# A change to a kernel

A Trainium2 kernel in raw Bass. Each change is traced through the code before it is run; then its result is given, and at the end why.

## The inputs

From the reference program:

~~~python
kernel_name = 'mk_decoder_postln_d2_seqx_r4_4b9cbd'
~~~

The reference program's inputs, by name, type and shape:

~~~text
x: float32 [8, 256, 256]
ctx_768: float32 [8, 77, 192]
L0_attn_Wq: float32 [256, 256]
L0_attn_Wk: float32 [256, 256]
L0_attn_Wv: float32 [256, 512]
L0_attn_Wg: float32 [256, 512]
L0_attn_gk_w1: float32 [256, 16]
L0_attn_gk_w2: float32 [16, 256]
L0_attn_gk_b2: float32 [256]
L0_attn_g_norm_w: float32 [128]
L0_attn_Wo: float32 [512, 256]
L0_xattn_Wq: float32 [256, 256]
L0_xattn_bq: float32 [256]
L0_xattn_Wkv: float32 [512, 192]
L0_xattn_bkv: float32 [512]
L0_xattn_Wo: float32 [256, 256]
L0_xattn_bo: float32 [256]
L0_ffn_Wg: float32 [256, 8]
L0_ffn_W1: float32 [8, 256, 512]
L0_ffn_W2: float32 [8, 256, 512]
L0_ffn_W3: float32 [8, 512, 256]
L1_attn_Wq: float32 [256, 256]
L1_attn_bq: float32 [256]
L1_attn_Wk: float32 [256, 256]
L1_attn_bk: float32 [256]
L1_attn_Wv: float32 [256, 256]
L1_attn_bv: float32 [256]
L1_attn_Wo: float32 [256, 256]
L1_attn_bo: float32 [256]
L1_xattn_Wq: float32 [256, 256]
L1_xattn_bq: float32 [256]
L1_xattn_Wk: float32 [192, 256]
L1_xattn_bk: float32 [256]
L1_xattn_Wv: float32 [192, 256]
L1_xattn_bv: float32 [256]
L1_xattn_Wo: float32 [256, 256]
L1_xattn_bo: float32 [256]
L1_ffn_gate_w: float32 [8, 256]
L1_ffn_w1: float32 [8, 256, 256]
L1_ffn_b1: float32 [8, 256]
L1_ffn_w2: float32 [8, 256, 256]
L1_ffn_b2: float32 [8, 256]
~~~

## The kernel

This version passes the check below. Parts that the changes do not touch are left out, as marked.

~~~python
from contextlib import ExitStack
import numpy as np
import concourse.bass as bass
from concourse import mybir
F32 = mybir.dt.float32
F32R = mybir.dt.float32r
I32 = mybir.dt.int32
BF16 = mybir.dt.bfloat16
ALU = mybir.AluOpType
ACT = mybir.ActivationFunctionType
AX = mybir.AxisListType
P = 128
B, L, D = 8, 256, 256
NT = L // P
KC = D // P
TILES = B * NT
PAIRS = B // 2
M, DC = 77, 192
# ... lines 19 to 23 left out
H, DH = 16, 16
HC = P // (2 * DH)
QC = H // HC
# ... lines 27 to 32 left out
CAP = int(1.25 * B * L / E)
assert CAP <= SLOTS1
TRASH = E * SLOTS1
ROWS = max(TILES0 * P, TRASH + 2 * B * L)
# ... lines 37 to 39 left out
BIG = 1e30
class Attn:
    def __init__(self, name, prefix, before, selfattn, clip):
        self.name, self.selfattn, self.clip = name, selfattn, clip
        self.prefix, self.pairs_before = prefix, before
        self.keys = P if selfattn else M
# ... lines 46 to 51 stand in the diff
        self.units_at_once = 4 // self.unit_heads
        self.PT_units = 2 * self.units_at_once
class Both:
    def __init__(self, steps):
        self.steps = steps
def in_turn(stages):
    for stage in stages:
        if isinstance(stage, Both):
# ... lines 60 to 66 left out
def build_program(nc, dram, out, rows_in, rows_out):
    with ExitStack() as ctx:
# ... lines 69 to 71 left out
        def S(name):
            if name not in sems:
                sems[name] = ctx.enter_context(nc.semaphore(name))
            return sems[name]
        ident = sb("ident", [P, P])
        causal = sb("causal", [P, 3, P])
        rowmask = sb("rowmask", [P, HC])
        lowrow = sb("lowrow", [P, 2])
        headrow = sb("headrow", [3 * H, H, P], BF16)
        identb = sb("identb", [P, P], BF16)
        winmask = sb("winmask", [P, 2, P], BF16)
        tiebreak = sb("tiebreak", [P, TILES, E])
        onemat = sb("onemat", [P, P])
        ones = sb("ones", [P, L])
# ... lines 86 to 96 left out
        always = {"ident": ident, "causal": causal, "rowmask": rowmask, "lowrow": lowrow, "headrow": headrow, "identb": identb,
                  "winmask": winmask, "tiebreak": tiebreak, "r0": r0, "r1": r1, "scan_reset": scan_reset, "tile_start": tile_start, "tile_no": tile_no, "base1": base1, "trash": trash}
# ... lines 99 to 119 left out
        def view(t, off, dims, rows=P):
            v = t[0:rows, off:off + int(np.prod(dims))]
# ... lines 122 to 133 left out
        def attn_items(n):
            return [(f"{n}_{w}", (KC, 2 * D)) for w in ("wq", "wk")] + [(f"{n}_{w}", (KC, D)) for w in ("wv", "wo")] + \
                   [(f"{n}_{w}", (QC,)) for w in ("bq", "bk")] + [(f"{n}_{w}", (D,)) for w in ("bv", "bo")]
        w0 = place(wreg, 0, WREG, [("a_wq", (KC, D)), ("a_wk", (KC, D)), ("a_wv", (KC, VD)), ("a_wg", (KC, VD)),
                                   ("a_w1", (KC, LOWRANK)), ("a_w2", (D,)), ("a_b2", (KC,)), ("a_gn", (GDV,)),
                                   ("a_wo", (VC, D))] + attn_items("x0"))
        w1 = place(wreg, 0, WREG, attn_items("s1") + attn_items("x1"))
        W = w0 | w1
        W["a_w2"] = W["a_w2"][0:LOWRANK, :]
# ... lines 143 to 145 left out
        bufs = []
        for p in range(2):
            o = p * (COMMON + REGION)
            b = place(arena, o, o + COMMON, [
                ("xT", (KC, L)), ("xtok", (NT, D)), ("ctxT", (2, M + 1)), ("xA", (NT, D)), ("xB", (NT, D)),
                ("xinT", (KC, L)), ("xb", (NT, D)), ("res", (NT, D)), ("xo", (NT, D)), ("xoT", (KC, L)),
                ("f", (KC,)), ("fx", (KC,)), ("ms", (8,)), ("rms", (8,)), ("st0", (6,)), ("st1", (6,)),
                ("mv", (NT, 2)), ("var", (NT,)), ("rstd", (NT,)), ("nm", (NT, H)), ("rec", (NT, H)),
                ("nmb", (NT * 3 * H // 2,)), ("nmr", (2 * NT * H,)), ("nmTf", (L // 2,))])
            o += COMMON
            b |= place(arena, o, o + REGION, [
                ("v", (NT, VD)), ("gw", (NT, VD)), ("th", (NT, VD)), ("zb", (KC, L)), ("la", (KC, L)),
                ("gl", (KC, L)), ("G", (KC, L)), ("qd", (KC, L)), ("kd", (KC, L)), ("qx", (KC, P)), ("g1", (L,)),
                ("AT", (GH * 3, P))])
            b |= place(arena, o + 3072, o + REGION, [("Eq", (KC, L)), ("Ek", (KC, L)), ("Dd", (KC, L))])
            b |= place(arena, o + 2048, o + REGION, [("sq", (NT, VD)), ("y", (NT, VD)), ("yT", (NT, VD))])
            b |= place(arena, o, o + REGION, [
                ("parts", (3 * QC * 2 * L,)), ("va", (NT, H, 2 * DH)), ("PT", (8, 2 * L)), ("OT", (4, L))])
            parts = nc.alloc_sbuf_tensor_at(f"sb_parts{p}", [P, 3 * QC * 2 * L], F32R, offset=arena_at + 4 * o)
            b |= place(parts, 0, 3 * QC * 2 * L, [("qh", (QC, L)), ("ql", (QC, L)), ("KB", (QC, HC, L))])
            b["KBm"] = view(parts, 2 * QC * L, (QC, HC, M))
            b |= place(arena, o + 3 * QC * 2 * L + 1024, o + REGION, [("qf", (QC, L)), ("kl", (QC, L)), ("kh", (QC, L)), ("kp", (QC, L))])
            b |= place(arena, o, o + 1024, [("onT", (KC, L)), ("on", (NT, D))])
            b["g1"] = b["g1"][0:LOWRANK, :]
            b["yg"] = view(arena, p * (COMMON + REGION), (2, NT, D))
            b["nmb"] = b["nmb"].bitcast(BF16).rearrange("p (t a h) -> p t a h", t=NT, a=3)
# ... lines 172 to 184 left out
        ps = ctx.enter_context(nc.psum_tensor("ps", [P, 8, 512], F32))
        def bank(p, n, k=1):
            return ps[:, 4 * p + n, :] if k == 1 else ps[:, 4 * p + n:4 * p + n + k, :]
        def halves(ap):
            return ap.rearrange("p (a b) -> p a b", a=2)
# ... lines 190 to 192 left out
        def load_weight(eng, n, signal):
            src = dram[n]
            dst = W.get(n, always.get(n))
            if n[-2:] in ("bv", "bo") or n == "a_gn":
                src = src.broadcast_to([P, src.shape[1]])
            if n in ("x0_wk", "x0_wv", "x1_wk", "x1_wv"):
                eng.dma_start(dst[:, 0, :], src[0:P, :]).then_inc(S(signal), 16)
                eng.dma_start(dst[0:DC - P, 1, :], src[P:DC, :]).then_inc(S(signal), 16)
            else:
                eng.dma_start(dst, src).then_inc(S(signal), 16)
# ... lines 203 to 206 left out
        def _(sp):
            def loads(b1, p, first):
                bf = bufs[p]
                if first:
                    sp.dma_start(bf.xT, dram["xT"][b1, :, :, :].rearrange("a k p t -> (a p) k t")).then_inc(S(f"a_in{p}"), 16)
                    sp.dma_start(bf.xtok, dram["x"][b1, :, :, :].rearrange("a t p d -> (a p) t d")).then_inc(S(f"a_in{p}"), 16)
                name = f"a_in{p}" if first else f"c_in{p}"
                sp.dma_start(bf.ctxT[:, 0, 0:M], dram["ctxT"][b1, 0:P, :].rearrange("a c m -> (a c) m")).then_inc(S(name), 16)
                sp.dma_start(bf.ctxT[0:DC - P, 1, 0:M], dram["ctxT"][b1, P:DC, :].rearrange("a c m -> (a c) m")).then_inc(S(name), 16)
            for p in range(2):
                loads(bass.ds(p, 1), p, True)
            for n in ("a_wv", "a_wg", "a_wq", "a_wk", "a_w1"):
                sp.dma_start(W[n], dram[n]).then_inc(S("a_weights"), 16)
# ... lines 220 to 301 left out
        def _(act):
            for n in always:
                load_weight(act, n, "a_weights")
            for n in ("a_w2", "a_b2", "a_gn", "a_wo"):
                load_weight(act, n, "a_weights")
            for n in x0_names:
                load_weight(act, n, "a_weights")
            nc.scalar.preload_act_table_set("natural_log_exp_and_others")
            def attn_stages(c, i):
# ... lines 311 to 317 stand in the diff
                        for k in range(QC):
                            ins = nc.scalar.activation(dst[:, k, :], bank(p, 2 + k // 2)[:, k % 2 * L:(k % 2 + 1) * L], ACT.Identity,
                                                       bias=W[f"{wn}_bq"][:, k:k + 1], scale=QSCALE)
# ... lines 321 to 327 stand in the diff
                            act.wait_ge(S(f"{n}_ST"), 2 * c.units * i + 2 * u + p + 1)
                            nc.scalar.activation(bufs[p].PT[0:c.keys, u % c.PT_units, :], bank(p, u % 2)[0:c.keys, :],
                                                 ACT.Exp).then_inc(S(f"{n}_PT"), 1)
                def heads(p):
                    act.wait_ge(S(f"{n}_OT_done"), 2 * i + p + 1)
                    nc.scalar.activation(bufs[p].OT, bank(p, 2, 2), ACT.Copy).then_inc(S(f"{n}_OT"), 1)
                def onT(p):
                    act.wait_ge(S(f"{n}_onT_done"), 2 * i + p + 1)
                    nc.scalar.activation(bufs[p].onT, halves(bank(p, 2)), ACT.Copy).then_inc(S(f"{n}_onT"), 1)
                return [xinT, q, shift, Both(probs), heads, onT]
            def outT(i):
                def stage(p):
                    act.wait_ge(S("xoT_done"), 2 * i + p + 1)
                    nc.scalar.activation(bufs[p].xoT, halves(bank(p, 2)), ACT.Copy).then_inc(S("xoT"), 1)
                return [stage]
            def gla_stages(i):
                def v(p):
                    act.wait_ge(S("a_v"), 2 * i + p + 1)
                    nc.scalar.activation(bufs[p].v, bank(p, 2, 2), ACT.Copy).then_inc(S("a_vs"), 1)
# ... lines 347 to 349 left out
                def lowrank(p):
                    act.wait_ge(S("a_g1_done"), 2 * i + p + 1)
                    nc.scalar.activation(bufs[p].g1, bank(p, 2)[0:LOWRANK, 0:L], ACT.Copy).then_inc(S("a_g1"), 1)
# ... lines 353 to 371 left out
                def yT(p):
                    act.wait_ge(S("a_yT_done"), 2 * i + p + 1)
                    nc.scalar.activation(bufs[p].yT, bank(p, 2, 2), ACT.Copy).then_inc(S("a_yT"), 1)
                return [lowrank, softplus, v, decay, gate, square, yT]
# ... lines 376 to 384 left out
            def tile0(j, p):
# ... lines 386 to 389 left out
                nc.scalar.activation(b.hT, chunks128(bank(p, 2)), ACT.Copy).then_inc(S("t_hT"), 1)
# ... lines 391 to 407 left out
        def _(dve):
# ... lines 409 to 415 left out
            def scale_bias(names, signal):
                for k, n in enumerate(names):
                    ins = v.tensor_scalar(W[n], W[n], QSCALE, None, ALU.mult)
# ... lines 419 to 421 left out
            v.tensor_scalar(W["a_gn"], W["a_gn"], 0.5, None, ALU.mult).then_inc(S("rescaled"), 1)
            def layernorm(n, p, i, src, dst):
# ... lines 424 to 426 left out
                v.bn_stats(b.st0, src[:, 0, :])
                v.bn_stats(b.st1, src[:, 1, :]).then_inc(S(f"{n}_stats"), 1)
# ... lines 429 to 432 left out
            def normalise(n, p, i, src, dst):
                b = bufs[p]
                dve.wait_ge(S(f"{n}_rstd"), 2 * i + p + 1)
                for t in range(NT):
                    ins = v.tensor_scalar(dst[:, t, :], src[:, t, :], b.mv[:, t, 0:1], b.rstd[:, t:t + 1],
                                          ALU.subtract, ALU.mult)
                ins.then_inc(S(f"{n}_out"), 1)
            def attn_stages(c, loop, xout):
                n, wn, i = c.prefix, c.name, loop + c.pairs_before
                def keys(p):
                    b, w = bufs[p], 2 * i + p + 1
                    dve.wait_ge(S(f"{n}_kv"), 4 * i + p + 1)
                    kp = bank(p, 0, 2).rearrange("p a b -> p (a b)")[:, 0:QC * c.nk].rearrange("p (a b) -> p a b", a=QC)
                    kl, kh, parts = b.kl[:, :, 0:c.nk], b.kh[:, :, 0:c.nk], b.kp[:, :, 0:c.nk]
                    v.tensor_tensor(kh.bitcast(F32R), kp, W[f"{wn}_bk"].unsqueeze(2).broadcast_to([P, QC, c.nk]), ALU.add)
                    for k in range(QC):
                        ins = v.tensor_scalar(kl[:, k, :], kp[:, k, :], W[f"{wn}_bk"][:, k:k + 1], lowrow[:, 0:1], ALU.add, ALU.mult)
                    ins.then_inc(S(f"{n}_kT"), 1)
                    dve.wait_ge(S(f"{n}_kT"), 2 * w - 1)
                    v.scalar_tensor_tensor(out=parts.bitcast(F32R), in0=kh, scalar=lowrow[:, 1:2], in1=kl,
                                           op0=ALU.mult, op1=ALU.add).then_inc(S(f"{n}_kT"), 1)
                def values(p):
                    b, w = bufs[p], 2 * i + p + 1
                    dve.wait_ge(S(f"{n}_kv"), 4 * i + 2 + p + 1)
                    bv = W[f"{wn}_bv"].rearrange("p (h d) -> p h d", h=H)
                    for t in range(c.key_tiles):
                        vp = halves(bank(p, 2))[:, t, :] if c.selfattn else bank(p, 1)[:, 0:D]
                        v.tensor_tensor(b.va[0:c.keys, t, :, 0:DH], vp.rearrange("p (h d) -> p h d", h=H)[0:c.keys],
                                        bv[0:c.keys], ALU.add)
# ... lines 462 to 468 stand in the diff
                    per = c.rounds // NT
                    hr = 2 * c.bank_heads
                    for r in range(c.rounds):
                        t, g = r // per, r % per
                        dve.wait_ge(S(f"{n}_S"), c.rounds * (2 * i + p) + r + 1)
                        src = bank(p, 2 * (r % 2), 2)[:, :, 0:c.bank_heads * c.nk].rearrange("p a (h k) -> p a h k", k=c.nk)
                        v.tensor_reduce(b.nm[:, t, g * hr:(g + 1) * hr].rearrange("p (a h) -> p a h", a=2), src,
                                        axis=AX.X, op=ALU.max, negate=True).then_inc(S(f"{n}_Smax"), 1)
                    dve.wait_ge(S(f"{n}_Smax"), c.rounds * w)
                    steps = 4 * (2 * i + p)
                    if c.clip:
# ... lines 480 to 484 left out
                    v.tensor_copy(b.nmb[:, :, 0, :], b.nmr[:, 0]).then_inc(S(f"{n}_nm"), 1)
                    dve.wait_ge(S(f"{n}_nm"), steps + 2)
                    v.tensor_tensor(b.nmr[:, 1], b.nmr[:, 0], b.nmb[:, :, 0, :], ALU.subtract).then_inc(S(f"{n}_nm"), 1)
                    dve.wait_ge(S(f"{n}_nm"), steps + 3)
                    v.tensor_copy(b.nmb[:, :, 1, :], b.nmr[:, 1]).then_inc(S(f"{n}_nm"), 1)
                    dve.wait_ge(S(f"{n}_nm"), steps + 4)
                    v.tensor_tensor(b.nmb[:, :, 2, :], b.nmr[:, 1], b.nmb[:, :, 1, :], ALU.subtract).then_inc(S(f"{n}_nmb"), 1)
                def clip():
                    for u in range(c.units):
                        for p in range(2):
                            dve.wait_ge(S(f"{n}_ST0"), 2 * c.units * loop + 2 * u + p + 1)
                            sc = bank(p, u % 2)[0:c.keys, :]
                            v.tensor_scalar(sc, sc, CLAMP, -CLAMP, ALU.min, ALU.max).then_inc(S(f"{n}_clip"), 1)
                def norm(p):
# ... lines 499 to 503 left out
                    v.tensor_tensor(b.on.rearrange("p t (h x) -> p t h x", h=H), o[:, :, :, 0:DH],
                                    b.rec.unsqueeze(3).broadcast_to([P, NT, H, DH]), ALU.mult).then_inc(S(f"{n}_on"), 1)
                def residual(p):
                    b, w = bufs[p], 2 * i + p + 1
                    dve.wait_ge(S(f"{n}_wo"), w)
                    dve.wait_ge(S(f"{n}_xb"), w)
                    v.tensor_tensor(b.res, halves(bank(p, 3)), b.xb, ALU.add).then_inc(S(f"{n}_res"), 1)
# ... lines 511 to 517 stand in the diff
                    v.tensor_copy(logits[:, bass.ds(tile + 2 * p, NT), :],
                                  bank(p, 3)[:, 0:NT * E].rearrange("p (t e) -> p t e", t=NT)).then_inc(S("logits"), 1)
                return [stage]
            def gla_stages(i):
                def gate(p):
                    b, w = bufs[p], 2 * i + p + 1
                    dve.wait_ge(S("a_th"), w)
                    v.scalar_tensor_tensor(out=b.gw, in0=b.th, scalar=1.0, in1=bank(p, 2, 2), op0=ALU.add,
                                           op1=ALU.mult).then_inc(S("a_gate"), 1)
                def zbias(p):
                    b, w = bufs[p], 2 * i + p + 1
                    dve.wait_ge(S("a_z"), w)
                    for k in range(KC):
                        ins = v.tensor_scalar(b.zb[:, k, :], bank(p, 3)[:, k * L:(k + 1) * L], W["a_b2"][:, k:k + 1], None, ALU.add)
                    ins.then_inc(S("a_zb"), 1)
                def sums(p):
# ... lines 534 to 538 left out
                    for k in range(KC):
                        ins = v.tensor_tensor_scan(b.G[:, k, :], ones[:, :], b.gl[:, k, :], 0.0, ALU.mult, ALU.add)
# ... lines 541 to 547 left out
                def scaled(p):
# ... lines 549 to 551 left out
                    v.scalar_tensor_tensor(out=b.qd, in0=halves(bank(p, 0)), scalar=GDK ** -0.5, in1=b.Eq,
                                           op0=ALU.mult, op1=ALU.mult).then_inc(S("a_qd"), 1)
                    v.tensor_tensor(b.kd, halves(bank(p, 1)), b.Ek, ALU.mult)
                    dve.wait_ge(S("a_qd"), w)
                    for k in range(KC):
                        ins = v.tensor_scalar(b.qx[:, k, :], b.qd[:, k, P:L], b.fx[:, k:k + 1], None, ALU.mult)
# ... lines 558 to 564 left out
                def gated(p):
                    b, w = bufs[p], 2 * i + p + 1
                    dve.wait_ge(S("a_sq"), w)
                    v.tensor_reduce(b.ms, b.sq.rearrange("p t (h d) -> p (t h) d", h=GH), axis=AX.X, op=ALU.add).then_inc(S("a_ms"), 1)
                    dve.wait_ge(S("a_gatew"), w)
                    v.tensor_tensor(b.y, bank(p, 0, 2), b.gw, ALU.mult).then_inc(S("a_y"), 1)
# ... lines 571 to 577 stand in the diff
                return [zbias, sums, scaled, gate, mask, gated, residual, final]
            with dve.Fori(0, PAIRS) as i:
                in_turn(gla_stages(i) + attn_stages(X0, i, lambda b: b.xo) + outlogits(i, 4 * i))
            chain = [0]
            def link(ins):
                chain[0] += 1
# ... lines 584 to 587 left out
            def router(nth, over_all):
                dve.wait_ge(S("logits"), 2 + B * nth)
                src = logits[:, :, :]
                for k in range(2):
                    link(v.tensor_reduce(top[:, 2 * k, :], src, axis=AX.X, op=ALU.max))
                    link(v.tensor_tensor(rt[:, :, :], src, wide(2 * k), ALU.is_equal))
# ... lines 594 to 596 left out
                    if k == 0:
                        link(v.scalar_tensor_tensor(out=masked[:, :, :], in0=hot[:, 0], scalar=-BIG, in1=logits[:, :, :],
                                                    op0=ALU.mult, op1=ALU.add))
                        src = masked[:, :, :]
                v.tensor_tensor(top[:, 4, :], top[:, 2, :], top[:, 0, :], ALU.subtract)
                v.tensor_tensor(rt[:, :, :], logits[:, :, :], wide(0), ALU.subtract).then_inc(S("top2"), 1)
                link(v.tensor_tensor(masked[:, :, :], hot[:, 0], hot[:, 1], ALU.add))
                v.memset(tick[:, :], 0.0).then_inc(S("chosen"), 1)
                dve.wait_ge(S("exp2"), nth)
                if over_all:
                    link(v.tensor_reduce(top[:, 6, :], rt[:, :, :], axis=AX.X, op=ALU.add))
                else:
                    link(v.tensor_scalar(top[:, 6, :], top[:, 5, :], 1.0, None, ALU.add))
# ... lines 610 to 615 left out
            def choose(dst, values):
                for k in range(2):
                    link(v.tensor_tensor(part[:, :, :], by_expert(hot[:, k]), values, ALU.mult))
                    link(v.tensor_reduce(dst[:, k, :], part[:, :, :].rearrange("p e t -> p t e"), axis=AX.X, op=ALU.add))
            def ranks(nth):
# ... lines 621 to 623 left out
                link(v.tensor_tensor_scan(part[:, :, :].rearrange("p e t -> p (e t)"), scan_reset[:, :],
                                          rank[:, :, :].rearrange("p e t -> p (e t)"), 0.0, ALU.mult, ALU.add))
                v.tensor_copy(cnt[:, 0, :], part[:, :, TILES - 1])
                link(v.tensor_tensor(rank[:, :, :], part[:, :, :], rank[:, :, :], ALU.subtract))
                link(v.tensor_tensor(rank[:, :, :], rank[:, :, :], by_expert(before.rearrange("p (t e) -> p t e", e=E)), ALU.add))
                link(v.tensor_tensor(rank[:, :, :], rank[:, :, :], by_expert(masked[:, :, :]), ALU.subtract))
            def dispatch0():
                link(v.tensor_tensor(part[:, :, :], over_tiles(cnt[:, 0, :]),
                                     tile_start[:, :].unsqueeze(1).broadcast_to([P, E, TILES]), ALU.is_gt))
                link(v.tensor_reduce(cnt[:, 1, :], part[:, :, :], axis=AX.X, op=ALU.add))
                link(v.tensor_tensor_scan(cnt[:, 2, :], ones[:, 0:E], cnt[:, 1, :], 0.0, ALU.mult, ALU.add))
                link(v.tensor_tensor(cnt[:, 3, :], cnt[:, 2, :], cnt[:, 1, :], ALU.subtract))
                link(v.tensor_scalar(cnt[:, 3, :], cnt[:, 3, :], float(P), None, ALU.mult))
                link(v.tensor_tensor(rank[:, :, :], rank[:, :, :], over_tiles(cnt[:, 3, :]), ALU.add))
# ... lines 638 to 642 left out
                link(v.tensor_reduce(owner[:, :], owned[:, :, :], axis=AX.X, op=ALU.add))
                link(v.tensor_scalar(owner[:, :], owner[:, :], float(E - 1), None, ALU.min))
                v.tensor_copy(owner_i[:, :], owner[:, :]).then_inc(S("dispatched"), 1)
            def dispatch1():
                link(v.tensor_scalar(cnt[:, 1, :], cnt[:, 0, :], float(CAP), None, ALU.is_le))
                link(v.tensor_tensor(rank[:, :, :], rank[:, :, :], over_tiles(base1[:, :]), ALU.add))
# ... lines 649 to 654 left out
                link(v.tensor_tensor(two, two, trash[:, :, :], ALU.add))
# ... lines 656 to 670 left out
            def outputs0(j, p, h, first=False):
                dve.wait_ge(S("t_y"), j + 1)
                if not first:
# ... lines 674 to 693 left out
            def mixed(i, ph, xout, first=False):
                def stats(p):
# ... lines 696 to 699 left out
                    for k in range(2):
                        for t in range(NT):
                            tile = 4 * i + 2 * p + t
                            before = xres[:, bass.ds(tile, 1), :].rearrange("p a d -> p (a d)") if k == 0 else b.res[:, t, :]
                            ins = v.scalar_tensor_tensor(out=b.res[:, t, :], in0=bufs[p].yg[:, k, t, :],
                                                         scalar=wts[:, k, bass.ds(tile, 1)], in1=before,
                                                         op0=ALU.mult, op1=ALU.add)
                        ins.then_inc(S("mixed" if k == 0 else "a_res"), 1)
                        if k == 0:
                            dve.wait_ge(S("mixed"), B * (ph - 1) + 2 * i + p + 1)
                    layernorm("a", p, i + ph * PAIRS, b.res, None)
                def final(p):
                    if ph == 2 and not first:
                        dve.wait_ge(S(f"stored{p}"), 16 * i)
                    normalise("a", p, i + ph * PAIRS, bufs[p].res, xout(bufs[p]))
                return [stats, final]
# ... lines 716 to 724 left out
            def outputs1(e, p, h, first=False):
                dve.wait_ge(S("e_y"), e + 1)
                if not first:
                    dve.wait_ge(S(f"e_out{p}"), 16 * h)
                b = experts1[p]
                v.tensor_tensor(b.y, ps[:, 4 + 2 * p:6 + 2 * p, :].rearrange("p a (t d) -> p (a t) d", d=D)[:, 0:ST1, :],
                                b.b2.unsqueeze(1).broadcast_to([P, ST1, D]), ALU.add).then_inc(S("e_ys"), 1)
# ... lines 732 to 746 left out
        def _(pool):
# ... lines 748 to 751 left out
            def rstd(n, p, i):
                b, w = bufs[p], 2 * i + p + 1
                pool.wait_ge(S(f"{n}_mv"), w)
                g.tensor_tensor(b.var, b.mv[:, :, 1], eps[:, 0:NT], ALU.add).then_inc(S(f"{n}_var"), 1)
                pool.wait_ge(S(f"{n}_var"), w)
                g.tensor_tensor(b.rstd, b.var, neghalf[:, 0:NT], ALU.pow).then_inc(S(f"{n}_rstd"), 1)
            def attn_stages(c, loop, before, xin):
                n, wn, i = c.prefix, c.name, loop + c.pairs_before
                def xb(p):
                    b = bufs[p]
                    pool.wait_ge(S(f"{before[0]}_out"), before[1] + 2 * loop + p + 1)
                    g.tensor_tensor(b.xb, xin(b), W[f"{wn}_bo"].unsqueeze(1).broadcast_to([P, NT, D]), ALU.add).then_inc(S(f"{n}_xb"), 1)
                def headkeys(p):
                    b, w = bufs[p], 2 * i + p + 1
                    pool.wait_ge(S(f"{n}_kT"), 2 * w)
                    kb = b.KB if c.selfattn else b.KBm
# ... lines 768 to 774 stand in the diff
                    pool.wait_ge(S("x_out"), first + 2 * i + p + 1)
                    g.tensor_copy(xres[:, bass.ds(4 * i + 2 * p, NT), :], bufs[p].xo).then_inc(S("store"), 1)
                return [stage]
            def scatter(nth):
                pool.wait_ge(S("dispatched"), 2 * nth - 1)
                pool.wait_ge(S("cleared"), 16)
# ... lines 781 to 785 left out
            def gather(i, ph):
                def stage(p):
                    w = B * (ph - 1) + 2 * i + p + 1
                    if not (ph == 1 and type(i) is int and i == 0):
                        pool.wait_ge(S("a_res"), B * ph + 2 * i + p - 1)
                    g.tensor_copy(gidx[:, p, :, :], gath[:, :, bass.ds(4 * i + 2 * p, NT)]).then_inc(S("gidx"), 1)
                    pool.wait_ge(S("gidx"), w)
                    g.tensor_tensor(ptick[:, :], eps[:, 0:1], eps[:, 0:1], ALU.add)
# ... lines 794 to 799 left out
            def gla_stages(i):
                def gate(p):
# ... lines 802 to 804 left out
                    g.tensor_tensor(gw, gw, W["a_gn"].unsqueeze(1).broadcast_to([P, NT * GH, GDV]), ALU.mult).then_inc(S("a_gatew"), 1)
                def rms(p):
                    b, w = bufs[p], 2 * i + p + 1
                    pool.wait_ge(S("a_ms"), w)
                    g.tensor_tensor(b.ms, b.ms, eps[:, :], ALU.add).then_inc(S("a_msv"), 1)
# ... lines 810 to 824 left out
            def second(i, last=False):
                stages = [lambda p: rstd("a", p, i + PAIRS)]
                if not last:
# ... lines 828 to 844 left out
        def _(pe):
            mm, tr = nc.tensor.matmul, nc.tensor.transpose
            def attn_stages(c, loop, before, xin, inputs):
                n, wn, i = c.prefix, c.name, loop + c.pairs_before
                def turn(p):
                    b = bufs[p]
# ... lines 851 to 875 stand in the diff
                        pe.wait_ge(S(f"{n}_qh"), w)
                    for t in range(c.key_tiles):
                        for k in range(KC):
                            if c.selfattn:
                                ins = mm(bank(p, 2)[:, t * D:(t + 1) * D], b.xinT[:, k, t * P:(t + 1) * P], W[f"{wn}_wv"][:, k, :],
                                         start=(k == 0), stop=(k == KC - 1))
                            else:
                                rows = (P, DC - P)[k]
                                ins = mm(bank(p, 1)[0:M, 0:D], b.ctxT[0:rows, k, 0:M], W[f"{wn}_wv"][0:rows, k, :],
                                         start=(k == 0), stop=(k == KC - 1))
                    ins.then_inc(S(f"{n}_kv"), 1)
                def scores(p):
                    b, w = bufs[p], 2 * i + p + 1
# ... lines 889 to 898 stand in the diff
                            h = (2 * g + j) * c.bank_heads
                            k, hh = h // HC, h % HC
                            dst = bank(p, 2 * (r % 2) + j)
                            ins = mm(dst[:, 0:c.bank_heads * c.nk], b.qh[:, k, t * P:(t + 1) * P],
                                     kb[:, k, hh:hh + c.bank_heads, :].rearrange("p h k -> p (h k)"),
                                     start=True, stop=not c.selfattn)
                            if c.selfattn:
                                for a in range(c.bank_heads):
                                    ins = mm(dst[:, a * L + (1 - t) * P:a * L + (2 - t) * P], identb[:, :], winmask[:, t, :],
                                             start=False, stop=(a == c.bank_heads - 1))
                        ins.then_inc(S(f"{n}_S"), 1)
                def shift(p):
# ... lines 911 to 943 stand in the diff
                        b = bufs[p]
                        pe.wait_ge(S(f"{n}_PT"), 2 * c.units * i + 2 * (u0 + c.units_at_once - 1) + p + 1)
                        for kt in range(c.key_tiles):
                            for j in range(4):
                                h = u0 * c.unit_heads + j
                                u, gg = h // c.unit_heads, h // 4
                                half = kt if c.selfattn else h % 2
                                ins = mm(bank(p, 2 + gg // 2)[32 * j:32 * j + 32, (gg % 2) * L:(gg % 2 + 1) * L],
# ... lines 952 to 973 stand in the diff
                    for t in range(NT):
                        for gg in range(4):
                            ins = tr(bank(p, t)[:, gg * P:(gg + 1) * P], b.OT[:, gg, t * P:(t + 1) * P], ident[:, :])
                    ins.then_inc(S(f"{n}_O"), 1)
                def turn_out(p):
                    b, w = bufs[p], 2 * i + p + 1
                    pe.wait_ge(S(f"{n}_on"), w)
                    for k in range(KC):
                        for t in range(NT):
                            ins = tr(bank(p, 2)[:, k * L + t * P:k * L + (t + 1) * P], b.on[:, t, k * P:(k + 1) * P], ident[:, :])
                    ins.then_inc(S(f"{n}_onT_done"), 1)
                def project_out(p):
                    b, w = bufs[p], 2 * i + p + 1
                    pe.wait_ge(S(f"{n}_onT"), w)
                    for t in range(NT):
                        for k in range(KC):
# ... lines 990 to 996 stand in the diff
                    pe.wait_ge(S("x_out"), first + w)
                    for k in range(KC):
                        for t in range(NT):
                            ins = tr(bank(p, 2)[:, k * L + t * P:k * L + (t + 1) * P], b.xo[:, t, k * P:(k + 1) * P], ident[:, :])
                    ins.then_inc(S("xoT_done"), 1)
                def route(p):
                    b, w = bufs[p], 2 * i + p + 1
                    pe.wait_ge(S("xoT"), first + w)
                    for t in range(NT):
                        for k in range(KC):
                            ins = mm(bank(p, 3)[:, t * E:(t + 1) * E], b.xoT[:, k, t * P:(t + 1) * P], r[:, k, :],
                                     start=(k == 0), stop=(k == KC - 1))
                    ins.then_inc(S("logits_done"), 1)
                return [turn, route]
            def gla_stages(i):
                def keys(p):
# ... lines 1013 to 1015 left out
                    for k in range(KC):
                        ins = mm(bank(p, 2)[0:LOWRANK, 0:L], W["a_w1"][:, k, :], b.xT[:, k, :], start=(k == 0), stop=(k == KC - 1))
                    ins.then_inc(S("a_g1_done"), 1)
                    for n, wt in enumerate(("a_wq", "a_wk")):
                        for m in range(KC):
                            for k in range(KC):
                                ins = mm(bank(p, n)[:, m * L:(m + 1) * L], W[wt][:, k, m * P:(m + 1) * P], b.xT[:, k, :],
                                         start=(k == 0), stop=(k == KC - 1))
                    ins.then_inc(S("a_qk"), 1)
                def decay(p):
                    b, w = bufs[p], 2 * i + p + 1
                    pe.wait_ge(S("a_g1"), w)
                    for m in range(KC):
                        ins = mm(bank(p, 3)[:, m * L:(m + 1) * L], W["a_w2"][:, m * P:(m + 1) * P], b.g1, start=True, stop=True)
                    ins.then_inc(S("a_z"), 1)
                def tokens(wt, signal):
                    def stage(p):
                        b, w = bufs[p], 2 * i + p + 1
                        pe.wait_ge(S("a_zb" if wt == "a_wv" else "a_vs"), w)
                        for t in range(NT):
                            for k in range(KC):
                                ins = mm(bank(p, 2 + t), b.xT[:, k, t * P:(t + 1) * P], W[wt][:, k, :],
# ... lines 1038 to 1040 left out
                def scores(p):
# ... lines 1042 to 1044 left out
                    for h in range(GH):
                        k, r = h // 2, slice(GDK * (h % 2), GDK * (h % 2) + GDK)
                        for a, (key, qry) in enumerate(((b.kd[r, k, 0:P], b.qd[r, k, 0:P]), (b.kd[r, k, P:L], b.qd[r, k, P:L]),
                                                        (b.kd[r, k, 0:P], b.qx[r, k, :]))):
                            ins = mm(bank(p, h)[:, a * P:(a + 1) * P], key, qry, start=True, stop=True)
                    ins.then_inc(S("a_A"), 1)
                def mix(p):
                    b, w = bufs[p], 2 * i + p + 1
                    pe.wait_ge(S("a_AT"), w)
                    for h in range(GH):
                        c = slice(h * GDV, (h + 1) * GDV)
                        mm(bank(p, 0)[:, c], b.AT[:, 3 * h, :], b.v[:, 0, c], start=True, stop=True)
                        mm(bank(p, 1)[:, c], b.AT[:, 3 * h + 2, :], b.v[:, 0, c], start=True, stop=False)
                        ins = mm(bank(p, 1)[:, c], b.AT[:, 3 * h + 1, :], b.v[:, 1, c], start=False, stop=True)
                    ins.then_inc(S("a_o"), 1)
                def turn(p):
                    b, w = bufs[p], 2 * i + p + 1
                    pe.wait_ge(S("a_yn"), w)
                    for t in range(NT):
                        for k in range(VC):
                            ins = tr(bank(p, 2 + t)[:, k * P:(k + 1) * P], b.y[:, t, k * P:(k + 1) * P], ident[:, :])
                    ins.then_inc(S("a_yT_done"), 1)
                def project_out(p):
                    b, w = bufs[p], 2 * i + p + 1
# ... lines 1069 to 1075 stand in the diff
            pe.wait_ge(S("a_weights"), a_loads)
            with pe.Fori(0, PAIRS) as i:
                in_turn(gla_stages(i) + attn_stages(X0, i, ("a", 0), lambda b: b.xA, "a_in") + out_stages(0, r0, i))
            def count(nth):
                pe.wait_ge(S("chosen"), nth)
                chosen = masked[:, :, :].rearrange("p t e -> p (t e)")
                mm(ps[:, 4, 0:P], causal[:, 0, :], chosen, start=True, stop=True)
                mm(ps[:, 4, P:2 * P], onemat[:, :], chosen, start=True, stop=True).then_inc(S("counted"), 1)
            def turn0(p, h):
                pe.wait_ge(S(f"t_in{p}"), 16 * (h + 1))
                for k in range(KC):
                    ins = tr(bank(p, 2)[:, k * P:(k + 1) * P], slots0[p].x[:, k * P:(k + 1) * P], ident[:, :])
# ... lines 1088 to 1092 left out
            def hidden0(p, e, a, signal):
                for k in range(KC):
                    ins = mm(bank(p, a), slots0[p].xT[:, k, :], weights0(e, a * KC * FH + k * FH, FH), start=(k == 0), stop=(k == KC - 1))
                ins.then_inc(S(signal), 1)
            def turn_hidden0(j, p):
                pe.wait_ge(S("t_h"), j + 1)
                for m in range(MC):
                    ins = tr(bank(p, 2)[:, m * P:(m + 1) * P], slots0[p].h[:, m * P:(m + 1) * P], ident[:, :])
                ins.then_inc(S("t_H"), 1)
            def outputs0(j, p, e, first=False):
                pe.wait_ge(S("t_hT"), j + 1)
                if not first:
                    pe.wait_ge(S("t_ys"), j - 1)
                for m in range(MC):
                    ins = mm(bank(p, 3)[:, 0:D], slots0[p].hT[:, m, :], weights0(e, 2 * KC * FH + m * D, D), start=(m == 0), stop=(m == MC - 1))
                ins.then_inc(S("t_y"), 1)
            def tile0(j, p, h, before=None, first=False, last=False):
# ... lines 1110 to 1115 left out
                if not last:
                    pe.wait_ge(S("t_hT"), j)
                    turn0(1 - p, h)
                outputs0(j - 1, 1 - p, before, first)
# ... lines 1120 to 1134 left out
            e = tile0(TILES0 - 1, 1, 0, last=True)
# ... lines 1136 to 1141 left out
            def turn1(p, h):
                pe.wait_ge(S(f"e_in{p}"), 16 * (h + 1))
                for k in range(KC):
                    for t in range(ST1):
                        ins = tr(ps[:, k, t * P:(t + 1) * P], experts1[p].x[:, t, k * P:(k + 1) * P], ident[:, :])
                ins.then_inc(S("e_X"), 1)
            def expert1(e, p, h, first=False, last=False):
# ... lines 1149 to 1151 left out
                for m in range(KC):
                    for k in range(KC):
                        ins = mm(ps[:, 2 + m, 0:SLOTS1], b.w1[:, k, m * P:(m + 1) * P], b.xT[:, k, :], start=(k == 0), stop=(k == KC - 1))
                    ins.then_inc(S("e_u"), 1)
                if not last:
                    turn1(1 - p, h + p)
                pe.wait_ge(S("e_h"), KC * (e + 1))
                if not first:
                    pe.wait_ge(S("e_ys"), e - 1)
                for t in range(ST1):
                    for m in range(KC):
                        ins = mm(ps[:, 4 + 2 * p + t // 2, (t % 2) * D:(t % 2 + 1) * D], b.hid[:, m, t * P:(t + 1) * P], b.w2[:, m, :],
# ... lines 1164 to 1173 left out
            expert1(E - 1, 1, E // 2 - 1, last=True)
def kernel(**inputs):
# ... lines 1176 to 1182 left out
    def cols(v):
        return v.reshape(-1, P).T
    d = {"x": a["x"].reshape(B, NT, P, D), "xT": a["x"].transpose(0, 2, 1).reshape(B, KC, P, L),
         "ctxT": a["ctx_768"].transpose(0, 2, 1)}
# ... lines 1187 to 1189 left out
    d["a_b2"] = cols(a["L0_attn_gk_b2"])
    d["a_gn"] = a["L0_attn_g_norm_w"][None]
    wkv = a["L0_xattn_Wkv"].reshape(H, 2, DH, DC)
    bkv = a["L0_xattn_bkv"].reshape(H, 2, DH)
# ... lines 1194 to 1224 left out
    low = (r // DH % 2).astype(np.float32)
# ... lines 1226 to 1237 left out
    for n, t in d.items():
        t = np.ascontiguousarray(t)
        arrays["in_" + n] = t
        dram[n] = nc.dram_tensor("in_" + n, t.shape, mybir.dt.from_np(t.dtype), kind="ExternalInput").ap()
# ... lines 1242 to 1247 left out
~~~

## The check

Each version is built for the chip and then run in the instruction-level simulator with its race detector on. The run must end, and the outputs must be finite and agree with the reference within bounds. A version can fail by a data race, a semaphore race, a deadlock, NaN or inf, wrong values, a read of memory that it has not written, or a refusal by the build. The simulator fills memory that was never written with NaN and refuses most reads of bytes that still belong to an earlier tile.

## Change 1, to the kernel above

~~~diff
--- before.py
+++ after.py
@@ -46,6 +46,7 @@
         self.key_tiles = NT if selfattn else 1
         self.nk = self.keys * self.key_tiles
         self.bank_heads = 2 if selfattn else 4
+        self.turn_bank = 1 if selfattn else 2
         self.rounds = NT * H // (2 * self.bank_heads)
         self.unit_heads = 1 if selfattn else 2
         self.units = H // self.unit_heads
@@ -311,7 +312,7 @@
                 n, wn, i = c.prefix, c.name, i + c.pairs_before
                 def xinT(p):
                     act.wait_ge(S(f"{n}_xT_done"), 2 * i + p + 1)
-                    nc.scalar.activation(bufs[p].xinT, halves(bank(p, 1)), ACT.Copy).then_inc(S(f"{n}_xinT"), 1)
+                    nc.scalar.activation(bufs[p].xinT, halves(bank(p, c.turn_bank)), ACT.Copy).then_inc(S(f"{n}_xinT"), 1)
                 def q(p):
                     act.wait_ge(S(f"{n}_q"), 2 * i + p + 1)
                     for dst in (bufs[p].qf, bufs[p].qh):
@@ -321,7 +322,7 @@
                     ins.then_inc(S(f"{n}_qh"), 1)
                 def shift(p):
                     act.wait_ge(S(f"{n}_nmT_done"), 2 * i + p + 1)
-                    nc.scalar.activation(bufs[p].nmT, bank(p, 0)[0:3 * H, 0:L], ACT.Copy).then_inc(S(f"{n}_nmT"), 1)
+                    nc.scalar.activation(bufs[p].nmT, bank(p, 3)[0:3 * H, 0:L], ACT.Copy).then_inc(S(f"{n}_nmT"), 1)
                 def probs():
                     for u in range(c.units):
                         for p in range(2):
@@ -462,7 +463,9 @@
                         v.memset(b.va[0:c.keys, t, :, DH:DH + 1], 1.0)
                         ins = v.memset(b.va[0:c.keys, t, :, DH + 1:2 * DH], 0.0)
                     ins.then_inc(S(f"{n}_va"), 1)
-                    dve.wait_ge(S(f"{n}_qh"), w)
+                def low(p):
+                    b = bufs[p]
+                    dve.wait_ge(S(f"{n}_qh"), 2 * i + p + 1)
                     v.tensor_tensor(b.ql, b.qf, b.qh, ALU.subtract).then_inc(S(f"{n}_qs"), 1)
                 def maxima(p):
                     b, w = bufs[p], 2 * i + p + 1
@@ -511,7 +514,7 @@
                     layernorm(n, p, i, b.res, None)
                 def final(p):
                     normalise(n, p, i, bufs[p].res, xout(bufs[p]))
-                return [keys, values, maxima] + [Both(clip)] * c.clip + [norm, residual, final]
+                return [keys, values, low, maxima] + [Both(clip)] * c.clip + [norm, residual, final]
             def outlogits(i, tile):
                 def stage(p):
                     dve.wait_ge(S("logits_done"), 2 * i + p + 1)
@@ -571,7 +574,7 @@
                 def residual(p):
                     b, w = bufs[p], 2 * i + p + 1
                     dve.wait_ge(S("a_wo"), w)
-                    v.tensor_tensor(b.res, halves(bank(p, 0)), b.xtok, ALU.add).then_inc(S("a_res"), 1)
+                    v.tensor_tensor(b.res, halves(bank(p, 3)), b.xtok, ALU.add).then_inc(S("a_res"), 1)
                     layernorm("a", p, i, b.res, None)
                 def final(p):
                     normalise("a", p, i, bufs[p].res, bufs[p].xA)
@@ -768,7 +771,7 @@
                     for k in range(QC):
                         ins = g.tensor_tensor(kb[:, k], b.kp[:, k, 0:c.nk].unsqueeze(1).broadcast_to([P, HC, c.nk]),
                                               rowmask[:, :].unsqueeze(2).broadcast_to([P, HC, c.nk]), ALU.mult)
-                    ins.then_inc(S(f"{n}_KB"), 1)
+                        ins.then_inc(S(f"{n}_KB"), 1)
                 return [xb, headkeys, lambda p: rstd(n, p, i)]
             def store(first, i):
                 def stage(p):
@@ -851,25 +854,27 @@
                     pe.wait_ge(S(f"{before[0]}_out"), before[1] + 2 * loop + p + 1)
                     for k in range(KC):
                         for t in range(NT):
-                            ins = tr(bank(p, 1)[:, k * L + t * P:k * L + (t + 1) * P], xin(b)[:, t, k * P:(k + 1) * P], ident[:, :])
+                            ins = tr(bank(p, c.turn_bank)[:, k * L + t * P:k * L + (t + 1) * P], xin(b)[:, t, k * P:(k + 1) * P], ident[:, :])
                     ins.then_inc(S(f"{n}_xT_done"), 1)
-                def project(p):
-                    b, w = bufs[p], 2 * i + p + 1
-                    pe.wait_ge(S(f"{n}_xinT"), w)
-                    def feat(first, wt, src, rows, cols):
-                        dst = bank(p, first, 2).rearrange("p a b -> p (a b)")
-                        for m in range(QC):
-                            for k in range(KC):
-                                ins = mm(dst[:, m * cols:(m + 1) * cols], wt[0:rows[k], k, m * P:(m + 1) * P],
-                                         src[0:rows[k], k, 0:cols], start=(k == 0), stop=(k == KC - 1))
-                        return ins
-                    feat(2, W[f"{wn}_wq"], b.xinT, (P, P), L).then_inc(S(f"{n}_q"), 1)
+                def feat(p, first, wt, src, rows, cols):
+                    dst = bank(p, first, 2).rearrange("p a b -> p (a b)")
+                    for m in range(QC):
+                        for k in range(KC):
+                            ins = mm(dst[:, m * cols:(m + 1) * cols], wt[0:rows[k], k, m * P:(m + 1) * P],
+                                     src[0:rows[k], k, 0:cols], start=(k == 0), stop=(k == KC - 1))
+                    return ins
+                def project_k(p):
+                    b = bufs[p]
                     if c.selfattn:
-                        ins = feat(0, W[f"{wn}_wk"], b.xinT, (P, P), L)
+                        pe.wait_ge(S(f"{n}_xinT"), 2 * i + p + 1)
+                        ins = feat(p, 0, W[f"{wn}_wk"], b.xinT, (P, P), L)
                     else:
                         pe.wait_ge(S(f"{inputs}{p}"), (64 if inputs == "a_in" else 32) * (loop + 1))
-                        ins = feat(0, W[f"{wn}_wk"], b.ctxT, (P, DC - P), M)
+                        ins = feat(p, 0, W[f"{wn}_wk"], b.ctxT, (P, DC - P), M)
                     ins.then_inc(S(f"{n}_kv"), 1)
+                def project_q(p):
+                    pe.wait_ge(S(f"{n}_xinT"), 2 * i + p + 1)
+                    feat(p, 2, W[f"{wn}_wq"], bufs[p].xinT, (P, P), L).then_inc(S(f"{n}_q"), 1)
                 def project_v(p):
                     b, w = bufs[p], 2 * i + p + 1
                     if c.selfattn:
@@ -889,10 +894,12 @@
                     kb = b.KB if c.selfattn else b.KBm
                     pe.wait_ge(S(f"{n}_qs"), w)
                     pe.wait_ge(S(f"{n}_va"), w)
-                    pe.wait_ge(S(f"{n}_KB"), w)
                     per = c.rounds // NT
                     for r in range(c.rounds):
                         t, g = r // per, r % per
+                        if t == 0:
+                            last = ((2 * g + 2) * c.bank_heads - 1) // HC
+                            pe.wait_ge(S(f"{n}_KB"), QC * (w - 1) + last + 1)
                         if r >= 2:
                             pe.wait_ge(S(f"{n}_Smax"), c.rounds * (2 * i + p) + r - 1)
                         for j in range(2):
@@ -911,33 +918,36 @@
                     b = bufs[p]
                     pe.wait_ge(S(f"{n}_nmb"), 2 * i + p + 1)
                     for t in range(NT):
-                        ins = mm(bank(p, 0)[0:3 * H, t * P:(t + 1) * P], b.nmb[:, t].rearrange("p a h -> p (a h)"), identb[:, :],
+                        ins = mm(bank(p, 3)[0:3 * H, t * P:(t + 1) * P], b.nmb[:, t].rearrange("p a h -> p (a h)"), identb[:, :],
                                  start=True, stop=True)
                     ins.then_inc(S(f"{n}_nmT_done"), 1)
                 def attend():
-                    def scoresT(p, u):
+                    def products(p, u):
                         b = bufs[p]
                         kb = b.KB if c.selfattn else b.KBm
-                        if u >= 2:
+                        if u < 2:
+                            pe.wait_ge(S(f"{n}_Smax"), c.rounds * (2 * i + p + 1))
+                        else:
                             pe.wait_ge(S(f"{n}_PT"), 2 * c.units * i + 2 * (u - 2) + p + 1)
-                        dst = bank(p, u % 2)
                         for a in range(2):
                             h = u if c.selfattn else 2 * u + a
                             kt = a if c.selfattn else 0
                             k, hh = h // HC, h % HC
-                            cols = dst[0:c.keys, a * L:(a + 1) * L]
+                            cols = bank(p, u % 2)[0:c.keys, a * L:(a + 1) * L]
                             key = kb[:, k, hh, kt * P:kt * P + c.keys]
-                            mm(cols, key, b.qh[:, k, :], start=(a == 0 or not c.clip), stop=False, skip_group_check=c.clip)
-                            ins = mm(cols, key, b.ql[:, k, :], start=False, stop=c.clip, skip_group_check=c.clip)
+                            mm(cols, key, b.qh[:, k, :], start=(a == 0), stop=False, skip_group_check=True)
+                            ins = mm(cols, key, b.ql[:, k, :], start=False, stop=c.clip, skip_group_check=True)
                             if c.selfattn:
-                                mm(cols[:, (1 - kt) * P:(2 - kt) * P], identb[:, :], winmask[:, kt, :], start=False, stop=False)
-                            if not c.clip:
-                                ins = mm(cols, headrow[:, h, 0:c.keys], b.nmT, start=False, stop=True)
-                        ins.then_inc(S(f"{n}_ST0" if c.clip else f"{n}_ST"), 1)
+                                ins = mm(cols[:, (1 - kt) * P:(2 - kt) * P], identb[:, :], winmask[:, kt, :], start=False, stop=False,
+                                         skip_group_check=True)
+                        if c.clip:
+                            ins.then_inc(S(f"{n}_ST0"), 1)
                     def shifted(p, u):
-                        pe.wait_ge(S(f"{n}_clip"), 2 * c.units * loop + 2 * u + p + 1)
+                        if c.clip:
+                            pe.wait_ge(S(f"{n}_clip"), 2 * c.units * loop + 2 * u + p + 1)
                         for a in range(2):
-                            ins = mm(bank(p, u % 2)[0:c.keys, a * L:(a + 1) * L], headrow[:, 2 * u + a, 0:c.keys], bufs[p].nmT,
+                            h = u if c.selfattn else 2 * u + a
+                            ins = mm(bank(p, u % 2)[0:c.keys, a * L:(a + 1) * L], headrow[:, h, 0:c.keys], bufs[p].nmT,
                                      start=False, stop=True, skip_group_check=True)
                         ins.then_inc(S(f"{n}_ST"), 1)
                     def values(p, u0):
@@ -952,22 +962,25 @@
                                          b.va[0:c.keys, kt, h, :], b.PT[0:c.keys, u % c.PT_units, half * L:(half + 1) * L],
                                          start=(kt == 0), stop=(kt == c.key_tiles - 1))
                         return ins
+                    for p, u in ((0, 0), (1, 0), (0, 1), (1, 1)) if c.clip else ((0, 0), (0, 1), (1, 0), (1, 1)):
+                        products(p, u)
+                    for p in range(2):
+                        shift(p)
+                    for p in range(2):
+                        pe.wait_ge(S(f"{n}_nmT"), 2 * i + p + 1)
+                        shifted(p, 0)
                     for u in range(c.units):
                         for p in range(2):
-                            if u == 0:
-                                pe.wait_ge(S(f"{n}_nmT"), 2 * i + p + 1)
-                            scoresT(p, u)
-                        if c.clip and u:
+                            if u + 1 < c.units:
+                                shifted(p, u + 1)
+                        for p in range(2):
+                            if u + 2 < c.units:
+                                products(p, u + 2)
+                        if (u + 1) % c.units_at_once == 0:
                             for p in range(2):
-                                shifted(p, u - 1)
-                        if u > c.units_at_once and u % c.units_at_once == 1:
-                            for p in range(2):
-                                values(p, u - 1 - c.units_at_once)
-                    if c.clip:
-                        for p in range(2):
-                            shifted(p, c.units - 1)
-                    for p in range(2):
-                        values(p, c.units - c.units_at_once).then_inc(S(f"{n}_OT_done"), 1)
+                                ins = values(p, u + 1 - c.units_at_once)
+                                if u + 1 == c.units:
+                                    ins.then_inc(S(f"{n}_OT_done"), 1)
                 def untranspose(p):
                     b, w = bufs[p], 2 * i + p + 1
                     pe.wait_ge(S(f"{n}_OT"), w)
@@ -990,7 +1003,11 @@
                             ins = mm(bank(p, 3)[:, t * D:(t + 1) * D], b.onT[:, k, t * P:(t + 1) * P], W[f"{wn}_wo"][:, k, :],
                                      start=(k == 0), stop=(k == KC - 1))
                     ins.then_inc(S(f"{n}_wo"), 1)
-                return [turn, project, project_v, scores, shift, Both(attend), untranspose, turn_out, project_out]
+                if c.selfattn:
+                    first = [turn, project_k, project_q, project_v]
+                else:
+                    first = [project_k, project_v, turn, project_q]
+                return first + [scores, Both(attend), untranspose, turn_out, project_out]
             def out_stages(first, r, i):
                 def turn(p):
                     b, w = bufs[p], 2 * i + p + 1
@@ -1069,7 +1086,7 @@
                     pe.wait_ge(S("a_yT"), w)
                     for t in range(NT):
                         for k in range(VC):
-                            ins = mm(bank(p, 0)[:, t * D:(t + 1) * D], b.yT[:, t, k * P:(k + 1) * P], W["a_wo"][:, k, :],
+                            ins = mm(bank(p, 3)[:, t * D:(t + 1) * D], b.yT[:, t, k * P:(k + 1) * P], W["a_wo"][:, k, :],
                                      start=(k == 0), stop=(k == VC - 1))
                     ins.then_inc(S("a_wo"), 1)
                 return [keys, decay, tokens("a_wv", "a_v"), tokens("a_wg", "a_g"), scores, mix, turn, project_out]
~~~

### Trace

1. The hunks in order.
- `Attn`: new `turn_bank`, 1 for self-attention, 2 for cross.
- ACT `xinT` reads `bank(p, c.turn_bank)`; ACT `shift` reads bank 3 instead of 0.
- DVE: `ql` moves out of `values` into a new stage `low`, placed after `values`.
- DVE GLA `residual` reads bank 3 instead of 0.
- Pool `headkeys`: `_KB` is incremented once per k.
- PE: `turn` writes `turn_bank`; `project` splits into `project_k` and `project_q`.
- PE `scores`: `_KB` is waited on per round while t == 0.
- PE `shift` writes bank 3; `scoresT` becomes `products` and `shifted`; the `attend` loop is reordered, with `shift` inside it.
- PE stage list: cross is `project_k, project_v, turn, project_q`.
- PE GLA `project_out` writes bank 3.

2. Constants. HC = 128/32 = 4, QC = 4. Cross: rounds = 2·16/8 = 4, units 8, units_at_once 2, PT_units 4. Self: rounds 8, units 16, units_at_once 4, PT_units 8. The body of `in_turn` is left out; the counts `2 * i + p + 1` fit each stage running p = 0, then p = 1.

3. `_kv` counts. Both lists issue `project_k` for p = 0, 1, then `project_v`, giving 4i+1 to 4i+4. These match `4 * i + p + 1` and `4 * i + 2 + p + 1`.

4. `_KB` counts. Each p adds 4. Cross, per = 2: g = 0 gives last = 7//4 = 1 and waits for 4(w−1)+2, for heads 0 to 7, chunks 0 and 1; g = 1 waits for +4. Self, per = 4: last = g, and round g uses h = 4g and 4g+2, chunk g. Each increment sits on the instruction writing `kb[:, k]`. All four chunks are awaited before t = 1.

5. Does the early cross `project_k` overwrite banks 0 and 1 under a reader? After GLA, these banks were last read by `gated` in `b.y = bank(p, 0, 2) * gw`. PE `turn` waits on `a_yn`, later in that chain, and `residual` now reads bank 3, so the old reader of bank 0 is gone. After S1, `norm` reads banks 0 and 1 and signals `_on`, which `turn_out` waits for. X1 `project_k` follows it in the PE stream.

6. GLA `project_out` into bank 3 waits on `a_yT`, which is the ACT copy of `bank(p, 2, 2)`. The next bank 3 write is `project_q`, behind `_xinT`, `_xT_done`, `a_out` and `residual`. Cross `turn` writes bank 2 after the `a_yT` or `_onT` wait, and `project_q` waits on `_xinT` before it overwrites bank 2.

7. Does cross `project_v` collide with `keys`? Cross `project_k` writes `QC * nk` = 4·77 = 308 columns, all in bank 0 (512 columns). `keys` reads `[:, 0:308]`, bank 0 only. `project_v` writes `bank(p, 1)[0:M, 0:D]`, another bank. `scores` overwrites both after the `_va` and `_KB` waits; `_KB` follows `_kT`.

8. What guards the SBUF that `keys` and `values` now write early? The DVE runs them after `residual` and `final` in its own stream. `KBm` aliases the GLA region, whose last reader is PE `project_out` reading `yT` (offsets 4096 to 5120 if `place` is sequential and VD = 512). `kh`, `kl` and `va` are written after `_kv`, which rides on a matmul issued after `project_out`. The Trainium skill, "TensorE: Matmul & The Clock Gate", states that matmuls complete in program order. In X1, S1's `onT` (offsets 0 to 512, inside `qh`) is rewritten only by ACT `q`, after `_q`.

9. Self order. `project_k` writes banks 0 and 1 after `pe.wait_ge(_xinT)`, which covers the ACT read of bank 1. `project_q` fills banks 2 and 3, and `project_v` waits on `_qh` under `if c.selfattn`. DVE `low` waits on `_qh` from ACT, which needs only `_q`. No cycle forms: `values` needs `_kv` from `project_v`, which needs ACT `q` alone.

10. First products. `products(p, u<2)` waits on `_Smax` ≥ rounds·w, so every `maxima` read of banks 0 to 3 has ended. `shift(p)` writes bank 3 after `_nmb`, later still. ACT copies bank 3 while PE works in banks 0 and 1 or on the other p. `values` writes banks 2 and 3 only after the `_nmT` waits for both p. The clip order: DVE issues `maxima(0)`, `maxima(1)`, then `clip`. `_nmb` comes out of `maxima`, ahead of `clip`, so `shift` does not wait on `clip`.

11. Increment order. With clip, `_ST0` rises as (0,0), (1,0), (0,1), (1,1), then u+2 with p = 0, 1, matching `2 * u + p + 1`. `_ST` comes only from `shifted`: u = 0 for both p, then u+1 for both p, the same formula. Without clip, the first four products increment nothing, so their order is free.

12. The loop, cross. u = 0: `shifted(·,1)`, then `products(·,2)` waits on `_PT` 1 and 2, which need `_ST` 1 and 2, already issued. u = 1: `shifted(·,2)`, `products(·,3)` waits on `_PT` 3 and 4; `values(p,0)` waits on `_PT` 2·1+p+1, from `shifted(·,1)`. u = 7: `values(p,6)` waits on `_PT` 14+p+1 and signals `_OT_done`. Self u = 15: `values(p,12)` does the same.

13. Can `Exp` of unit u overwrite a PT slot that `values` still reads? Cross: slot 0 is rewritten by unit 4, released by `shifted(·,4)` at u = 3; `values(p,0)` was issued at u = 1. Slot 2: unit 6 is released at u = 5, `values(p,2)` issued at u = 3. Self: unit 8 is released at u = 7, `values(p,0)` at u = 3; unit 12 at u = 11, `values(p,4)` at u = 7. The `_ST` increment rides on a later matmul, and completion is in order.

14. Written-bits. The Trainium skill, "PSUM — Partial Sum Buffer", says a starting matmul clears the bits of its whole bank on the quadrants it writes; a non-starting one overwrites where the bit is clear and adds where it is set. `start=(a == 0)` clears the bank, a = 0 fills columns 0 to 255, and a = 1 overwrites columns 256 to 511, then adds `ql` and the mask. `shifted` adds to both halves. Between `products(p,u)` and `shifted(p,u)` the other starts go to the opposite bank, banks 2 and 3, or the other p. DVE clip writes leave the bits unchanged. For 77 keys the quadrants are the same for every write.

15. Bank reuse. `products(p,u+2)` reuses bank u%2 after `_PT` of unit u, the last ACT read. Clip of unit u+2 waits on `_ST0`, and `shifted` waits on `_clip`. The interleaved groups of `products` and `shifted` all carry `skip_group_check=True`.

16. Weighing. The forecast is a pass: no cycle, count mismatch or unguarded bank appears. The riskiest new access is cross `project_k` and `project_v` writing banks 0 and 1 before any `_out` wait. It is closed by the `a_yn` wait (GLA) or the `_on` wait (S1) earlier in the PE stream, together with the move of `residual` to bank 3. The lines that drive layer 1 are left out and stay untested.

Verdict before the run: it passes the check (chance of passing: 77 in 100).

### Result

The version passed the check.

## Why change 1 passed

A near version failed with a data race:

~~~text
PsumBankConflict: PSUM bank conflict (core 0): DVE READ(ps) and the earlier PE WRITE(ps) both use PSUM bank 4, partitions 0-31, and nothing orders them: the earlier instruction is PE instruction #2574 and engine DVE is only synchronized with PE instructions through #2570.
Prior Instruction I-4732 :  PE Matmult out=[dt.float32@ps_set+2304:[[4096, 77], [1, 256]]] in=[dt.float32r@sb_parts1_50_set+1024:[[6144, 128], [1, 256]], dt.float32r@sb_parts1_50_set+2125:[[6144, 128], [1, 77]]] start_tensor_calc=False stop_tensor_calc=True tile_size=(128, 128) tile_position=(0, 0)  update:S[x_ST0]++1
[cut]
~~~

From that version to this one:

~~~diff
--- before.py
+++ after.py
@@ -963,7 +963,6 @@
                                          start=(kt == 0), stop=(kt == c.key_tiles - 1))
                         return ins
-                    for p in range(2):
-                        products(p, 0)
-                        products(p, 1)
+                    for p, u in ((0, 0), (1, 0), (0, 1), (1, 1)) if c.clip else ((0, 0), (0, 1), (1, 0), (1, 1)):
+                        products(p, u)
                     for p in range(2):
                         shift(p)
~~~

The rule comes from the code: a wait on a count of one engine's increments covers the writes issued up to that count, so the right write has to be among these. DVE `clip` waits for `_ST0` at `2 * c.units * loop + 2 * u + p + 1`, so counts 1 to 4 must mean (p,u) = (0,0), (1,0), (0,1), (1,1). The `if c.clip` tuple issues `products` in that order. Without clip, `products` increments nothing.

The near version issued (0,0), (0,1), (1,0), (1,1). Count 2 then came from (0,1), in bank 1, yet it released `clip` for p = 1, u = 0, which reads `bank(1, 0)` = 4·1+0 = bank 4, and nothing orders that read after `products(1, 0)`. The message agrees: bank 4, and a prior matmul carrying `S[x_ST0]++1` on 77 partitions at offset 2304 = 4·512+256, the a = 1 half. Each product is 4 matmuls, matching #2570 against #2574. The DVE reader is not named in the cut message; in the printed code the only DVE instruction behind a `_ST0` wait is the `tensor_scalar` of `clip`.

The Trainium skill, "PSUM — Partial Sum Buffer", says two engines on one bank and quadrant at once raise a collision error and corrupt data, so that order could harm a chip if the two overlap there (not run).

The trace in hindsight. Step 11 decided it: it matched the `_ST0` order (0,0), (1,0), (0,1), (1,1) to `2 * u + p + 1`, the order that the near version broke.

Steps 2 and 10 assumed the left-out body of `in_turn`. Steps 5 and 6 assumed that `a_yn` and `a_out` follow the `gated` and `residual` reads; those increments are left out or built in partly left-out code. Step 8 guessed the offsets from `place` and VD = 512. The pass shows no fault at these points, nor in the layer 1 lines that step 16 doubted, for the simulator only; it does not confirm the guessed offsets.

To carry over. When a change reorders the prologue of a loop whose instructions increment a semaphore shared by both buffer sets, list the increments in issue order and match each count to the waiter's formula, including the PSUM bank that count releases.
